# A change to a kernel

A Trainium2 kernel in raw Bass for eight cores. Each change is traced through the code before it is run; then its result is given, and at the end why.

## The inputs

From the reference program:

~~~python
kernel_name = 'mk_dlrm_tower_d1_rec_r8_34e5f5'
~~~

The reference program's inputs, by name, type and shape, before any split over the cores:

~~~text
dense_ctx: float32 [1024, 16]
ids: int32 [1024, 39]
tbl_0: float32 [12500, 16]
tbl_1: float32 [125000, 16]
tbl_2: float32 [1250, 16]
tbl_3: float32 [125000, 16]
tbl_4: float32 [12500, 16]
tbl_5: float32 [125000, 16]
tbl_6: float32 [125000, 16]
tbl_7: float32 [1000, 16]
tbl_8: float32 [1250, 16]
tbl_9: float32 [12500, 16]
tbl_10: float32 [12500, 16]
tbl_11: float32 [1000, 16]
tbl_12: float32 [1000, 16]
tbl_13: float32 [125000, 16]
tbl_14: float32 [125000, 16]
tbl_15: float32 [125000, 16]
tbl_16: float32 [1000, 16]
tbl_17: float32 [125000, 16]
tbl_18: float32 [1250, 16]
tbl_19: float32 [1000, 16]
tbl_20: float32 [125000, 16]
tbl_21: float32 [1000, 16]
tbl_22: float32 [1250, 16]
tbl_23: float32 [12500, 16]
tbl_24: float32 [125000, 16]
tbl_25: float32 [125000, 16]
tbl_26: float32 [1250, 16]
tbl_27: float32 [1000, 16]
tbl_28: float32 [1250, 16]
tbl_29: float32 [12500, 16]
tbl_30: float32 [125000, 16]
tbl_31: float32 [1250, 16]
tbl_32: float32 [125000, 16]
tbl_33: float32 [1000, 16]
tbl_34: float32 [125000, 16]
tbl_35: float32 [1000, 16]
tbl_36: float32 [1000, 16]
tbl_37: float32 [12500, 16]
tbl_38: float32 [12500, 16]
W_top1: float32 [272, 512]
b_top1: float32 [512]
W_top2: float32 [512, 256]
b_top2: float32 [256]
W_top3: float32 [256, 1]
L0_rec_W1: float32 [128, 39, 39]
L0_rec_b1: float32 [128]
L0_rec_W2: float32 [128, 128, 39]
L0_rec_b2: float32 [128]
~~~

## The kernel

This version passes the check below.

~~~python
from contextlib import ExitStack
import numpy as np
import concourse.bass as bass
from concourse import mybir
F32 = mybir.dt.float32
F32R = mybir.dt.float32r
I32 = mybir.dt.int32
U32 = mybir.dt.uint32
U8 = mybir.dt.uint8
ALU = mybir.AluOpType
ACT = mybir.ActivationFunctionType
AX_X = mybir.AxisListType.X
CORES = 8
P = 128
BANK = 512
J = 3
FIRST_TILES = (1, 1, 2)
RING = 5
DVE_BANKS = (2, 5, 8)
def shapes(rows, M, D):
    per_tile = P // D
    tiles = list(FIRST_TILES)
    tiles += [J] * ((rows // per_tile - sum(tiles)) // J)
    gathers = [(n * per_tile + J - 1) // J for n in tiles]
    assert sum(tiles) * per_tile == rows and tiles[-1] == J
    return gathers, tiles
def build(nc, a, y_out_dram):
    M, D, S = a["M"], a["D"], a["S"]
    H1, H2 = a["W_top1"].shape[1], a["W_top2"].shape[1]
    DC = a["dense"].shape[0]
    ROWS = a["dense"].shape[1]
    gathers, tiles = shapes(ROWS, M, D)
    NGR, NT = len(gathers), sum(tiles)
    JM = J * M
    SHIFTS = (M + 1) // 2
    CH = (SHIFTS + J - 1) // J
    LAST_ROWS = (SHIFTS - J * (CH - 1)) * M
    PIECES = [(0, CH // 2), (CH // 2, CH - 1), (CH - 1, CH)]
    NP = len(PIECES)
    MB = BANK // S
    NQ = (M + MB - 1) // MB
    per_tile = P // D
    dve_banks = list(DVE_BANKS)
    act_banks = [q for q in range(NQ) if q not in dve_banks]
    NA, NV = len(act_banks), len(dve_banks)
    gather0 = [sum(gathers[:g]) for g in range(NGR)]
    tile0 = [sum(tiles[:g]) for g in range(NGR)]
    group_of = [g for g in range(NGR) for _ in range(tiles[g])]
    width = [J * n * D for n in gathers]
    used = [n * P for n in tiles]
    WIDE = max(used)
    AB = MB * NA - (MB * NQ - M)
    BLOCKS = AB + 1
    assert act_banks[-1] == NQ - 1 and (NA, NV, AB) == (7, 3, 27)
    assert NQ == 2 * RING and S == P and BANK % used[0] == 0
    FIRST_GATHERS = 12
    GATHERS = {(t, v): 2 if t < 4 and v < 2 else 1 for t in range(8) for v in range(3)}
    def pool_adds(t):
        return 1 if t < 4 else 3
    def pool_steps(t):
        return sum(pool_adds(n) for n in range(t))
    def fold_adds(t):
        return 7 if pool_adds(t) == 1 else 6
    def fold_steps(t):
        return sum(fold_adds(n) for n in range(t))
    def fields(q):
        return range(MB * q, min(MB * q + MB, M))
    def piece_rows(n):
        return JM if n < NP - 1 else LAST_ROWS
    with ExitStack() as ctx:
        def sb(name, shape, dt=F32):
            return ctx.enter_context(nc.sbuf_tensor(name, shape, dt))
        def sem(name):
            return ctx.enter_context(nc.semaphore(name))
        y_bank = ctx.enter_context(nc.psum_tensor("y_bank", [P, RING, BANK], F32))
        x1_bank = ctx.enter_context(nc.psum_tensor("x1_bank", [P, BANK], F32))
        x0_bank = ctx.enter_context(nc.psum_tensor("x0_bank", [P, BANK], F32))
        p2_bank = ctx.enter_context(nc.psum_tensor("p2_bank", [P, BANK], F32))
        circle = [nc.dram_tensor(f"circle{g}", [2 * M, width[g]], F32, kind="Internal").ap() for g in range(NGR)]
        idx_parts = sb("idx_parts", [JM, 2, sum(gathers)], I32)
        sel_raw = sb("sel_raw", [JM, CH + 1, JM], U8)
        sel = sb("sel", [JM, CH + 1, JM], F32R)
        row_mask = sb("row_mask", [JM, J])
        apart = sb("apart", [JM, J, gathers[0] * D])
        apart_high = sb("apart_high", [JM, J, gathers[0] * D], F32R)
        apart_low = sb("apart_low", [JM, J, gathers[0] * D], F32R)
        idx = sb("idx", [JM, sum(gathers)], I32)
        emb = sb("emb", [JM, sum(gathers) * D])
        near = sb("near", [JM, 2, WIDE])
        pairs = sb("pairs", [JM, 2, CH, WIDE])
        w1_parts = sb("w1_parts", [JM, 2, CH, S])
        w1_sum, w1_other = w1_parts[:, 0], w1_parts[:, 1]
        w2_high = sb("w2_high", [P, M * S], F32R)
        w2_low = sb("w2_low", [P, M * S], F32R)
        ident = sb("ident", [M, M])
        row_sum = sb("row_sum", [P, per_tile])
        b1_col = sb("b1_col", [P, 1])
        x0 = sb("x0", [P, 2, J * M])
        x1_full = sb("x1_full", [P, 2, WIDE])
        x1_high = sb("x1_high", [P, 2, WIDE], F32R)
        x1_low = sb("x1_low", [P, 2, WIDE], F32R)
        scaled = sb("scaled", [P, 2, BLOCKS, S])
        w2_raw = sb("w2_raw", [P, M * S])
        x2 = sb("x2", [P, 2, S])
        p1 = sb("p1", [P, ROWS])
        p2 = sb("p2", [P, ROWS])
        dense = sb("dense", [DC, ROWS])
        wt1 = sb("wt1", [P, 2, H1])
        wt1_dense = sb("wt1_dense", [DC, H1])
        wt2 = sb("wt2", [P, H1 // P, H2])
        wt3 = sb("wt3", [P, H2 // P])
        bt1 = sb("bt1", [P, H1 // P])
        bt2 = sb("bt2", [P, H2 // P])
        h1 = sb("h1", [P, H1 // P, ROWS])
        h2 = sb("h2", [P, H2 // P, ROWS])
        y_row = sb("y_row", [1, ROWS])
        idx_in = sem("idx_in")
        idx_ready = sem("idx_ready")
        gathered = [sem(f"gathered{g}") for g in range(NGR)]
        circle_out = [sem(f"circle_out{g}") for g in range(NGR)]
        pairs_in = [sem(f"pairs_in{g}") for g in range(NGR)]
        small_in = sem("small_in")
        w1_in = sem("w1_in")
        sel_in = sem("sel_in")
        sel_rounded = sem("sel_rounded")
        apart_step = sem("apart_step")
        apart_split = sem("apart_split")
        spread = sem("spread")
        near_copied = sem("near_copied")
        w2_in = [sem(f"w2_in{n}") for n in range(NQ // 2)]
        mask_in = sem("mask_in")
        top_in = sem("top_in")
        w1_step = sem("w1_step")
        w2_rounded = sem("w2_rounded")
        w2_split = sem("w2_split")
        paired = sem("paired")
        x0_turned = sem("x0_turned")
        x0_copied = sem("x0_copied")
        l1_done = sem("l1_done")
        x1_rounded = sem("x1_rounded")
        x1_split = sem("x1_split")
        p1_reduced = sem("p1_reduced")
        y_for_act = sem("y_for_act")
        y_for_dve = sem("y_for_dve")
        act_scaled = sem("act_scaled")
        dve_read = sem("dve_read")
        fold_step = sem("fold_step")
        pool_added = sem("pool_added")
        folded = sem("folded")
        p2_summed = sem("p2_summed")
        p2_copied = sem("p2_copied")
        top_sum = sem("top_sum")
        h1_by_act = sem("h1_by_act")
        h1_by_dve = sem("h1_by_dve")
        h2_by_act = sem("h2_by_act")
        h2_by_dve = sem("h2_by_dve")
        y_copied = sem("y_copied")
        y_out = sem("y_out")
        block = ctx.enter_context(nc.Block())
        SMALL = 16 * 5
        TOP = 16 * 7
        CHUNK_BANKS = (CH + 1) * used[0] // BANK
        SUM_AFTER = 1
        h1_banks = [x1_bank[:, 0:ROWS], x0_bank[:, 0:ROWS], y_bank[:, 1, 0:ROWS], y_bank[:, 2, 0:ROWS]]
        h2_banks = [y_bank[:, 0, 0:ROWS], y_bank[:, 3, 0:ROWS]]
        out_bank = y_bank[0:1, RING - 1, 0:ROWS]
        def w2_cols(q):
            return slice(q * BANK, q * BANK + S * len(fields(q)))
        def w2_to_low(engine, q):
            cols = w2_cols(q)
            engine.wait_ge(w2_rounded, q + 1)
            return engine.tensor_tensor(w2_low[:, cols], w2_raw[:, cols], w2_high[:, cols].bitcast(F32), ALU.subtract)
        def bank_blocks(n):
            return slice(MB * n, MB * n + len(fields(act_banks[n])))
        def form_pairs(engine, g, n):
            c0, c1 = PIECES[n]
            rows = piece_rows(n)
            out = pairs[0:rows, g % 2, c0:c1, 0:used[g]]
            if g == 0:
                engine.wait_ge(near_copied, 1)
                engine.wait_ge(spread, CHUNK_BANKS)
                far = y_bank[0:rows, 0:CHUNK_BANKS, :].rearrange("p b n -> p (b n)")
                far = far.rearrange("p (c n) -> p c n", n=used[0])[:, 1 + c0:1 + c1, :]
            else:
                engine.wait_ge(pairs_in[g], 16 * 2 * J)
                far = out
            base = near[0:rows, g % 2, 0:used[g]].unsqueeze(1).to_broadcast([rows, c1 - c0, used[g]])
            return engine.tensor_tensor(out, far, base, ALU.mult)
        IN_FIRST = {"pe": {-1: {5: [0, 1], 6: [2, 3], 7: [4, 5], 8: ["x0", 6]}},
                    "act": {-1: {5: ["maps"]}},
                    "dve": {-1: {1: [0, 1, 2], 2: ["x0", "maps"]}}}
        IN_ONE = {"pe": {-1: {3: [0], 4: [1], 5: [2], 6: [3], 7: [4, 5], 8: ["x0", 6]}},
                  "act": {-1: {5: ["maps"]}},
                  "dve": {-1: {0: [0], 1: [1, 2], 2: ["x0", "maps"]}}}
        IN_TWO = {"pe": {-2: {4: [0], 6: [1], 8: [2], 9: [3]}, -1: {0: ["x0"], 1: [4], 2: [5], 3: [6]}},
                  "act": {-1: {3: ["maps"]}},
                  "dve": {-2: {0: [0], 1: [1], 2: [2]}, -1: {1: ["x0", "maps"]}}}
        IN_THREE = {"pe": {-3: {2: [0], 4: [1], 7: [2]}, -2: {2: [3], 4: [4], 7: [5]}, -1: {0: ["x0"], 2: [6]}},
                    "act": {-1: {3: ["maps"]}},
                    "dve": {-4: {2: [0]}, -3: {2: [1]}, -2: {2: [2]}, -1: {1: ["x0", "maps"]}}}
        PLANS = {1: IN_FIRST, 2: IN_ONE, 3: IN_TWO}
        def planned(engine, t, place):
            found = []
            for g in range(1, NGR):
                plan = PLANS.get(g, IN_THREE)[engine]
                found += [(g, task) for task in plan.get(t - tile0[g], {}).get(place, [])]
            return found
        @block.sync
        def _(sp):
            sp.dma_start(idx_parts[:, :, :], a["idx"]).then_inc(idx_in, 16)
            sp.dma_start(sel_raw[:, :, :], a["sel"]).then_inc(sel_in, 16)
            sp.dma_start(row_mask[:, :], a["row_mask"]).then_inc(mask_in, 16)
            sp.dma_start(ident[:, :], a["ident"]).then_inc(small_in, 16)
            sp.dma_start(b1_col[:, :], a["b1"]).then_inc(small_in, 16)
            sp.dma_start(row_sum[:, :], a["row_sum"]).then_inc(small_in, 16)
            for n in range(2):
                sp.dma_start(scaled[:, n, AB, :], a["b2"].to_broadcast([P, S])).then_inc(small_in, 16)
            for g in range(1, NGR):
                n = gathers[g] * D
                sp.wait_ge(gathered[g], 16 * gathers[g])
                for j in range(J):
                    src = emb[j * M:(j + 1) * M, gather0[g] * D:gather0[g] * D + n]
                    dst = circle[g][:, j * n:(j + 1) * n].rearrange("(r f) c -> f r c", f=M)
                    sp.dma_start(dst, src.unsqueeze(1).to_broadcast([M, 2, n])).then_inc(circle_out[g], 16)
                sp.wait_ge(circle_out[g], 16 * J)
                if g >= 2:
                    sp.wait_ge(l1_done, g - 1)
                    sp.wait_ge(x0_turned, g - 1)
                for j in range(J):
                    chunks = CH if (CH - 1) * J + j < SHIFTS else CH - 1
                    rows = circle[g][j:j + M, 0:used[g]]
                    shifted = bass.AP(rows.tensor, rows.offset,
                                      [[width[g], M], [J * width[g], chunks], [1, used[g]]])
                    sp.dma_start(pairs[j * M:(j + 1) * M, g % 2, 0:chunks, 0:used[g]], shifted).then_inc(pairs_in[g], 16)
                    sp.dma_start(near[j * M:(j + 1) * M, g % 2, 0:used[g]],
                                 circle[g][0:M, 0:used[g]]).then_inc(pairs_in[g], 16)
                if g == 3:
                    sp.dma_start(dense[:, :], a["dense"]).then_inc(top_in, 16)
                    sp.dma_start(wt1_dense[:, :], a["W_top1"][2 * P:2 * P + DC, :]).then_inc(top_in, 16)
                    sp.dma_start(wt1[:, :, :], a["W_top1"][0:2 * P, :].rearrange("(c p) n -> p c n", p=P)).then_inc(top_in, 16)
                    sp.dma_start(wt2[:, :, :], a["W_top2"].rearrange("(c p) n -> p c n", p=P)).then_inc(top_in, 16)
                    sp.dma_start(wt3[:, :], a["W_top3"]).then_inc(top_in, 16)
                    sp.dma_start(bt1[:, :], a["b_top1"]).then_inc(top_in, 16)
                    sp.dma_start(bt2[:, :], a["b_top2"]).then_inc(top_in, 16)
            sp.wait_ge(y_copied, 1)
            sp.dma_start(y_out_dram, y_row[:, :]).then_inc(y_out, 16)
            sp.wait_ge(y_out, 16)
        @block.gpsimd
        def _(pool):
            def gather(begin, end):
                for n in range(begin, end):
                    g = [g for g in range(NGR) if n >= gather0[g]][-1]
                    pool.indirect_dma_start(emb[:, n * D:(n + 1) * D], None, a["table"],
                                            bass.IndirectOffsetOnAxis(ap=idx[:, n:n + 1].bitcast(U32), axis=0)
                                            ).then_inc(gathered[g], 16)
            pool.wait_ge(idx_in, 16)
            pool.tensor_tensor(idx[:, :], idx_parts[:, 0, :], idx_parts[:, 1, :], ALU.add).then_inc(idx_ready, 1)
            pool.wait_ge(idx_ready, 1)
            def add_bank(t, n):
                pool.wait_ge(act_scaled, NA * t + 5 + n)
                if n:
                    pool.wait_ge(pool_added, pool_steps(t) + n)
                pool.tensor_tensor(scaled[:, t % 2, 12:16, :], scaled[:, t % 2, 12:16, :],
                                   scaled[:, t % 2, 16 + 4 * n:20 + 4 * n, :], ALU.add).then_inc(pool_added, 1)
            def add_last(t, n):
                pool.wait_ge(act_scaled, NA * t + 3 + n)
                if n:
                    pool.wait_ge(pool_added, pool_steps(t) + n)
                pool.tensor_tensor(scaled[:, t % 2, 4:8, :], scaled[:, t % 2, 4:8, :],
                                   scaled[:, t % 2, 8 + 4 * n:12 + 4 * n, :], ALU.add).then_inc(pool_added, 1)
            done = FIRST_GATHERS
            gather(0, done)
            for t in range(NT):
                for v in range(NV):
                    pool.wait_ge(y_for_dve, NV * t + v + 1)
                    if v < 2 and t and pool_adds(t - 1) == 3:
                        pool.wait_ge(fold_step, fold_steps(t - 1) + 1 + v)
                        add_bank(t - 1, v + 1)
                    elif v == 2 and t < NT - 1:
                        if t:
                            pool.wait_ge(folded, t)
                        add_bank(t, 0)
                    gather(done, done + GATHERS.get((t, v), 0))
                    done += GATHERS.get((t, v), 0)
            for n in range(3):
                add_last(NT - 1, n)
            assert done == sum(gathers)
        @block.tensor
        def _(pe):
            def turn_x0(g):
                if g == 0:
                    pe.wait_ge(small_in, SMALL)
                    pe.wait_ge(near_copied, 1)
                else:
                    pe.wait_ge(pairs_in[g], 16 * 2 * J)
                    pe.wait_ge(x0_copied, g)
                for u in range(tiles[g]):
                    mm = pe.transpose(x0_bank[:, u * M:(u + 1) * M], near[0:M, g % 2, u * P:(u + 1) * P], ident[:, :])
                mm.then_inc(x0_turned, 1)
            def spread_x0():
                pe.wait_ge(sel_rounded, 1)
                pe.wait_ge(apart_split, 1)
                for c in range(CH + 1):
                    begin = c * used[0] % BANK
                    dst = y_bank[0:JM, c * used[0] // BANK, begin:begin + used[0]]
                    for part, last in (apart_low, False), (apart_high, True):
                        mm = pe.matmul(dst, sel[:, c, :], part[:, :, :].rearrange("p j n -> p (j n)")[:, 0:used[0]],
                                       start=not last, stop=last)
                    if (c + 1) * used[0] % BANK == 0:
                        mm.then_inc(spread, 1)
            def layer1(g, c):
                if c == 0 and g:
                    pe.wait_ge(x1_rounded, g)
                n = [n for n in range(NP) if PIECES[n][0] <= c < PIECES[n][1]][0]
                if c == PIECES[n][0]:
                    pe.wait_ge(paired, NP * g + n + 1)
                rows = piece_rows(n)
                mm = pe.matmul(x1_bank[:, 0:used[g]], w1_sum[0:rows, c, :], pairs[0:rows, g % 2, c, 0:used[g]],
                               start=(c == 0), stop=(c == CH - 1))
                if c == CH - 1:
                    mm.then_inc(l1_done, 1)
            def layer2(t, q):
                g = group_of[t]
                u = t - tile0[g]
                if u == 0 and q == 0:
                    if g == 0:
                        pe.wait_ge(x1_rounded, 1)
                    else:
                        pe.wait_ge(x1_split, g)
                if t == 0:
                    pe.wait_ge(w2_in[q // 2], 16)
                if t == 1:
                    pe.wait_ge(w2_split, q + 1)
                before, n_t = (q - RING, t) if q >= RING else (q + RING, t - 1)
                if n_t >= 0:
                    if before in act_banks:
                        pe.wait_ge(act_scaled, NA * n_t + act_banks.index(before) + 1)
                    else:
                        pe.wait_ge(dve_read, NV * n_t + dve_banks.index(before) + 1)
                n = S * len(fields(q))
                cols = slice(BANK * q, BANK * q + n)
                high = x1_high[:, g % 2, u * P:(u + 1) * P]
                low = x1_low[:, g % 2, u * P:(u + 1) * P]
                dst = y_bank[:, q % RING, 0:n]
                if t == 0:
                    mm = pe.matmul(dst, x1_full[:, 0, 0:P], w2_raw[:, cols], start=True, stop=True)
                else:
                    pe.matmul(dst, low, w2_high[:, cols], start=True, stop=False)
                    pe.matmul(dst, high, w2_low[:, cols], start=False, stop=False)
                    mm = pe.matmul(dst, high, w2_high[:, cols], start=False, stop=True)
                mm.then_inc(y_for_act if q in act_banks else y_for_dve, 1)
            def sum_rows(t):
                pe.wait_ge(folded, t + 1)
                pe.matmul(p2_bank[:, t * per_tile:(t + 1) * per_tile], x2[:, t % 2, :], row_sum[:, :],
                          start=True, stop=True).then_inc(p2_summed, 1)
            spread_x0()
            turn_x0(0)
            pe.wait_ge(w1_step, 2)
            for c in range(CH):
                layer1(0, c)
            for t in range(NT):
                for q in range(NQ):
                    layer2(t, q)
                    for g, task in planned("pe", t, q):
                        if task == "x0":
                            turn_x0(g)
                        else:
                            layer1(g, task)
                    if q == SUM_AFTER and t >= 2:
                        sum_rows(t - 2)
            pe.wait_ge(top_in, TOP)
            pe.wait_ge(p1_reduced, NGR)
            for c in range(H1 // P):
                cols = slice(c * P, (c + 1) * P)
                if c == 2:
                    sum_rows(NT - 2)
                    pe.wait_ge(act_scaled, NA * NT)
                pe.matmul(h1_banks[c], wt1_dense[:, cols], dense[:, :], start=True, stop=False)
                pe.matmul(h1_banks[c], wt1[:, 0, cols], p1[:, :], start=False, stop=False)
            sum_rows(NT - 1)
            pe.wait_ge(p2_copied, 1)
            for c in range(H1 // P):
                cols = slice(c * P, (c + 1) * P)
                pe.matmul(h1_banks[c], wt1[:, 1, cols], p2[:, :], start=False, stop=True).then_inc(top_sum, 1)
            for c in range(H2 // P):
                for k in range(H1 // P):
                    if c == 0:
                        pe.wait_ge(h1_by_dve if k % 2 else h1_by_act, k // 2 + 1)
                    mm = pe.matmul(h2_banks[c], wt2[:, k, c * P:(c + 1) * P], h1[:, k, :], start=(k == 0), stop=(k == H1 // P - 1))
                mm.then_inc(top_sum, 1)
            for k in range(H2 // P):
                pe.wait_ge(h2_by_dve if k % 2 else h2_by_act, k // 2 + 1)
                mm = pe.matmul(out_bank, wt3[:, k:k + 1], h2[:, k, :], start=(k == 0), stop=(k == H2 // P - 1))
            mm.then_inc(top_sum, 1)
        @block.scalar
        def _(act):
            def scale(t, n):
                q, g = act_banks[n], group_of[t]
                u = t - tile0[g]
                if n == 0:
                    if u == 0:
                        act.wait_ge(x0_copied, g + 1)
                    if t >= 2:
                        act.wait_ge(folded, t - 1)
                act.wait_ge(y_for_act, NA * t + n + 1)
                for k, m in enumerate(fields(q)):
                    ins = act.activation(scaled[:, t % 2, MB * n + k, :], y_bank[:, q % RING, k * S:(k + 1) * S],
                                         ACT.Copy, scale=x0[:, g % 2, u * M + m:u * M + m + 1])
                ins.then_inc(act_scaled, 1)
            def first_maps(g):
                act.wait_ge(l1_done, g + 1)
                if g >= 2:
                    act.wait_ge(p1_reduced, g - 1)
                ins = act.activation(x1_full[:, g % 2, 0:used[g]], x1_bank[:, 0:used[g]], ACT.Relu, bias=b1_col[:, 0:1])
                if g == 0:
                    ins.then_inc(x1_rounded, 1)
                    return
                act.activation(x1_high[:, g % 2, 0:used[g]], x1_bank[:, 0:used[g]],
                               ACT.Relu, bias=b1_col[:, 0:1]).then_inc(x1_rounded, 1)
            def w2_to_high(q):
                cols = w2_cols(q)
                act.wait_ge(w2_in[q // 2], 16)
                act.activation(w2_high[:, cols], w2_raw[:, cols], ACT.Copy).then_inc(w2_rounded, 1)
            act.dma_start(w1_parts[:, :, :, :], a["w1"]).then_inc(w1_in, 16)
            act.wait_ge(sel_in, 16)
            act.activation(sel[:, :, :], sel_raw[:, :, :], ACT.Copy).then_inc(sel_rounded, 1)
            act.wait_ge(gathered[0], 16 * gathers[0])
            for n in range(NQ // 2):
                cols = slice(2 * BANK * n, min(2 * BANK * (n + 1), M * S))
                act.dma_start(w2_raw[:, cols], a["w2"][:, cols]).then_inc(w2_in[n], 16)
            act.wait_ge(spread, 1)
            act.activation(near[:, 0, 0:used[0]], y_bank[0:JM, 0, 0:used[0]], ACT.Copy).then_inc(near_copied, 1)
            for q in range(3):
                w2_to_high(q)
            act.wait_ge(small_in, SMALL)
            first_maps(0)
            for q in range(3, 5):
                w2_to_high(q)
            for t in range(NT):
                for n in range(NA):
                    scale(t, n)
                    if t == 0 and n < 5:
                        w2_to_high(5 + n)
                    for g, task in planned("act", t, n):
                        assert task == "maps"
                        first_maps(g)
            act.wait_ge(p2_summed, NT)
            act.activation(p2[:, :], p2_bank[:, 0:ROWS], ACT.Copy).then_inc(p2_copied, 1)
            for c in range(0, H1 // P, 2):
                act.wait_ge(top_sum, c + 1)
                act.activation(h1[:, c, :], h1_banks[c], ACT.Relu, bias=bt1[:, c:c + 1]).then_inc(h1_by_act, 1)
            act.wait_ge(top_sum, H1 // P + 1)
            act.activation(h2[:, 0, :], h2_banks[0], ACT.Relu, bias=bt2[:, 0:1]).then_inc(h2_by_act, 1)
            act.wait_ge(top_sum, H1 // P + H2 // P + 1)
            act.activation(y_row[:, :], out_bank, ACT.Copy).then_inc(y_copied, 1)
        @block.vector
        def _(dve):
            def macs(t, v):
                g, q = group_of[t], dve_banks[v]
                u = t - tile0[g]
                dve.wait_ge(act_scaled, NA * t + v + 1)
                dve.wait_ge(y_for_dve, NV * t + v + 1)
                slot = 0 if t == NT - 1 else MB * v
                if t == NT - 1 and v:
                    dve.wait_ge(dve_read, NV * t + v)
                for n in range(MB):
                    m = MB * q + n
                    mine = scaled[:, t % 2, slot + n, :]
                    ins = dve.scalar_tensor_tensor(out=mine, in0=y_bank[:, q % RING, n * S:(n + 1) * S],
                                                   scalar=x0[:, g % 2, u * M + m:u * M + m + 1], in1=mine,
                                                   op0=ALU.mult, op1=ALU.add)
                ins.then_inc(dve_read, 1)
            def add_blocks(t, first, other, n):
                mine = scaled[:, t % 2, first:first + n, :]
                return dve.tensor_tensor(mine, mine, scaled[:, t % 2, other:other + n, :], ALU.add)
            def fold_early(t):
                dve.wait_ge(dve_read, NV * (t + 1))
                add_blocks(t, 0, 6, 6).then_inc(fold_step, 1)
            def fold_late(t):
                dve.wait_ge(fold_step, fold_steps(t) + 1)
                if pool_adds(t) == 1:
                    dve.wait_ge(act_scaled, NA * (t + 1))
                    add_blocks(t, 0, 20, 6).then_inc(fold_step, 1)
                else:
                    add_blocks(t, 0, 3, 3).then_inc(fold_step, 1)
            def fold_end(t):
                dve.wait_ge(pool_added, pool_steps(t + 1))
                if pool_adds(t) == 1:
                    steps = [(12, 26, 2), (0, 12, 4), (0, 3, 3), (0, 1, 1), (0, 2, 1)]
                else:
                    steps = [(0, 12, 3), (0, 15, 1), (0, 1, 1), (0, 2, 1)]
                for n, (first, other, wide) in enumerate(steps):
                    dve.wait_ge(fold_step, fold_steps(t) + 2 + n)
                    add_blocks(t, first, other, wide).then_inc(fold_step, 1)
                to_map(t, fold_steps(t + 1))
            def fold_last(t):
                dve.wait_ge(pool_added, pool_steps(t + 1))
                dve.wait_ge(act_scaled, NA * t + 6)
                add_blocks(t, 20, 4, 4).then_inc(fold_step, 1)
                dve.wait_ge(dve_read, NV * (t + 1))
                dve.wait_ge(fold_step, fold_steps(t) + 1)
                add_blocks(t, 0, 20, 4).then_inc(fold_step, 1)
                dve.wait_ge(act_scaled, NA * (t + 1))
                for n, (other, wide) in enumerate([(24, 4), (2, 2), (1, 1)]):
                    dve.wait_ge(fold_step, fold_steps(t) + 2 + n)
                    add_blocks(t, 0, other, wide).then_inc(fold_step, 1)
                to_map(t, fold_steps(t) + 5)
            def to_map(t, steps):
                dve.wait_ge(fold_step, steps)
                if t >= 2:
                    dve.wait_ge(p2_summed, t - 1)
                dve.tensor_scalar(x2[:, t % 2, :], scaled[:, t % 2, 0, :], 0.0, None, ALU.max).then_inc(folded, 1)
            def copy_x0(g):
                dve.wait_ge(x0_turned, g + 1)
                if g >= 2:
                    dve.wait_ge(act_scaled, NA * (tile0[g - 2] + tiles[g - 2]))
                dve.tensor_copy(x0[:, g % 2, 0:tiles[g] * M], x0_bank[:, 0:tiles[g] * M]).then_inc(x0_copied, 1)
            def maps_to_low(g):
                dve.wait_ge(x1_rounded, g + 1)
                dve.tensor_tensor(x1_low[:, g % 2, 0:used[g]], x1_full[:, g % 2, 0:used[g]],
                                  x1_high[:, g % 2, 0:used[g]].bitcast(F32), ALU.subtract).then_inc(x1_split, 1)
            def sum_p1(g):
                rows = slice(tile0[g] * per_tile, (tile0[g] + tiles[g]) * per_tile)
                dve.tensor_reduce(p1[:, rows], x1_full[:, g % 2, 0:used[g]].rearrange("p (b d) -> p b d", d=D),
                                  AX_X, ALU.add).then_inc(p1_reduced, 1)
            dve.wait_ge(w1_in, 16)
            dve.memset(w1_other[0:M, 0, :], 0.0).then_inc(w1_step, 1)
            dve.wait_ge(w1_step, 1)
            dve.tensor_tensor(w1_sum, w1_sum, w1_other, ALU.add).then_inc(w1_step, 1)
            dve.wait_ge(mask_in, 16)
            dve.wait_ge(gathered[0], 16 * gathers[0])
            n = gathers[0] * D
            together = emb[:, 0:n].unsqueeze(1).to_broadcast([JM, J, n])
            mask = row_mask[:, :].unsqueeze(2).to_broadcast([JM, J, n])
            dve.tensor_tensor(apart[:, :, :], together, mask, ALU.mult).then_inc(apart_step, 1)
            dve.tensor_tensor(apart_high[:, :, :], together, mask, ALU.mult).then_inc(apart_step, 1)
            dve.wait_ge(apart_step, 2)
            dve.tensor_tensor(apart_low[:, :, :], apart[:, :, :], apart_high[:, :, :].bitcast(F32),
                              ALU.subtract).then_inc(apart_split, 1)
            for n in range(NP):
                form_pairs(dve, 0, n).then_inc(paired, 1)
            copy_x0(0)
            for q in range(4):
                w2_to_low(dve, q).then_inc(w2_split, 1)
            for t in range(NT):
                for v in range(NV):
                    macs(t, v)
                    if t == 0:
                        for q in range(4 + 2 * v, 6 + 2 * v):
                            w2_to_low(dve, q).then_inc(w2_split, 1)
                    for g, task in planned("dve", t, v):
                        if task == "x0":
                            copy_x0(g)
                        elif task == "maps":
                            maps_to_low(g)
                        else:
                            form_pairs(dve, g, task).then_inc(paired, 1)
                    if t and v == 0:
                        fold_late(t - 1)
                    elif t and v == 1:
                        fold_end(t - 1)
                    elif v == 2 and t < NT - 1:
                        fold_early(t)
                if t == tile0[group_of[t]]:
                    sum_p1(group_of[t])
            fold_last(NT - 1)
            for c in range(1, H1 // P, 2):
                dve.wait_ge(top_sum, c + 1)
                dve.tensor_scalar(h1[:, c, :], h1_banks[c], bt1[:, c:c + 1], 0.0,
                                  ALU.add, ALU.max).then_inc(h1_by_dve, 1)
            dve.wait_ge(top_sum, H1 // P + 2)
            dve.tensor_scalar(h2[:, 1, :], h2_banks[1], bt2[:, 1:2], 0.0,
                              ALU.add, ALU.max).then_inc(h2_by_dve, 1)
def kernel(**inputs):
    import concourse.bacc as bacc
    from concourse.bass_utils import run_bass_kernel_spmd
    ids = np.ascontiguousarray(inputs["ids"])
    dense = np.ascontiguousarray(inputs["dense_ctx"])
    W1 = np.ascontiguousarray(inputs["L0_rec_W1"])
    W2 = np.ascontiguousarray(inputs["L0_rec_W2"])
    tables = [np.ascontiguousarray(inputs[f"tbl_{n}"]) for n in range(ids.shape[1])]
    M, D, S = ids.shape[1], tables[0].shape[1], W1.shape[0]
    rows = ids.shape[0] // CORES
    gathers, tiles = shapes(rows, M, D)
    per_tile = P // D
    shifts = (M + 1) // 2
    chunks = (shifts + J - 1) // J
    start = np.cumsum([0] + [t.shape[0] for t in tables[:-1]]).astype(np.int32)
    idx_base = np.ascontiguousarray(np.repeat(np.tile(start, J)[:, None], sum(gathers), axis=1))
    part_h = np.tile(np.arange(M), J)
    part_k = np.repeat(np.arange(J), M)
    h = part_h[:, None] + np.zeros((1, chunks), np.int64)
    k = part_k[:, None] + J * np.arange(chunks)[None, :]
    m = (h + k) % M
    wanted = np.concatenate([part_h[None, :], m.T], axis=0)
    sel = (part_h[:, None, None] == wanted[None, :, :]).astype(np.uint8)
    arrays = {
        "table": np.concatenate(tables, axis=0),
        "sel": sel,
        "row_mask": (part_k[:, None] == np.arange(J)[None, :]).astype(np.float32),
        "w1": np.stack([W1[:, h, m].transpose(1, 2, 0), W1[:, m, h].transpose(1, 2, 0)], axis=1),
        "w2": np.ascontiguousarray(W2.transpose(1, 2, 0)).reshape(S, M * S),
        "ident": np.eye(M, dtype=np.float32),
        "row_sum": np.repeat(np.eye(per_tile, dtype=np.float32), D, axis=0),
        "b1": np.ascontiguousarray(inputs["L0_rec_b1"]).reshape(S, 1),
        "b2": np.ascontiguousarray(inputs["L0_rec_b2"]).reshape(1, S),
        "W_top1": np.ascontiguousarray(inputs["W_top1"]),
        "W_top2": np.ascontiguousarray(inputs["W_top2"]),
        "W_top3": np.ascontiguousarray(np.ascontiguousarray(inputs["W_top3"]).reshape(-1, P).T),
        "b_top1": np.ascontiguousarray(np.ascontiguousarray(inputs["b_top1"]).reshape(-1, P).T),
        "b_top2": np.ascontiguousarray(np.ascontiguousarray(inputs["b_top2"]).reshape(-1, P).T),
    }
    def by_gather(part):
        groups, begin = [], 0
        for n_gathers, n_tiles in zip(gathers, tiles):
            block = part[begin:begin + J * n_gathers].reshape(J, n_gathers, M)
            groups.append(block.transpose(0, 2, 1).reshape(J * M, n_gathers))
            begin += n_tiles * per_tile
        return np.stack([np.concatenate(groups, axis=1), idx_base], axis=1)
    in_maps = []
    for core in range(CORES):
        mine = slice(core * rows, (core + 1) * rows)
        in_maps.append({**arrays, "idx": by_gather(ids[mine]), "dense": np.ascontiguousarray(dense[mine].T)})
    nc = bacc.Bacc("TRN2", target_bir_lowering=False, num_devices=CORES)
    aps = {"M": M, "D": D, "S": S}
    for name, array in in_maps[0].items():
        aps[name] = nc.dram_tensor(f"in_{name}", array.shape, mybir.dt.from_np(array.dtype), kind="ExternalInput").ap()
    out = nc.dram_tensor("y", (1, rows), F32, kind="ExternalOutput").ap()
    build(nc, aps, out)
    res = run_bass_kernel_spmd(nc, [{f"in_{name}": array for name, array in each.items()} for each in in_maps], core_ids=list(range(CORES)))
    return np.concatenate([res.results[c]["y"].reshape(rows, 1) for c in range(CORES)], axis=0)
~~~

## The check

Each version is built for the chip and then run in the instruction-level simulator with its race detector on. The run must end, and the outputs must be finite and agree with the reference within bounds. A version can fail by a data race, a semaphore race, a deadlock, NaN or inf, wrong values, a read of memory that it has not written, or a refusal by the build. The simulator fills memory that was never written with NaN and refuses most reads of bytes that still belong to an earlier tile.

## Change 1, to the kernel above

~~~diff
--- before.py
+++ after.py
@@ -262,12 +262,11 @@
                     pool.wait_ge(pool_added, pool_steps(t) + n)
                 pool.tensor_tensor(scaled[:, t % 2, 12:16, :], scaled[:, t % 2, 12:16, :],
                                    scaled[:, t % 2, 16 + 4 * n:20 + 4 * n, :], ALU.add).then_inc(pool_added, 1)
-            def add_last(t, n):
-                pool.wait_ge(act_scaled, NA * t + 3 + n)
-                if n:
-                    pool.wait_ge(pool_added, pool_steps(t) + n)
+            def add_last(t):
+                pool.wait_ge(folded, t)
+                pool.wait_ge(act_scaled, NA * t + 3)
                 pool.tensor_tensor(scaled[:, t % 2, 4:8, :], scaled[:, t % 2, 4:8, :],
-                                   scaled[:, t % 2, 8 + 4 * n:12 + 4 * n, :], ALU.add).then_inc(pool_added, 1)
+                                   scaled[:, t % 2, 8:12, :], ALU.add).then_inc(pool_added, 1)
             done = FIRST_GATHERS
             gather(0, done)
             for t in range(NT):
@@ -282,8 +281,7 @@
                         add_bank(t, 0)
                     gather(done, done + GATHERS.get((t, v), 0))
                     done += GATHERS.get((t, v), 0)
-            for n in range(3):
-                add_last(NT - 1, n)
+            add_last(NT - 1)
             assert done == sum(gathers)
         @block.tensor
         def _(pe):
@@ -494,15 +492,13 @@
                     add_blocks(t, first, other, wide).then_inc(fold_step, 1)
                 to_map(t, fold_steps(t + 1))
             def fold_last(t):
-                dve.wait_ge(pool_added, pool_steps(t + 1))
-                dve.wait_ge(act_scaled, NA * t + 6)
-                add_blocks(t, 20, 4, 4).then_inc(fold_step, 1)
+                dve.wait_ge(pool_added, pool_steps(t) + 1)
                 dve.wait_ge(dve_read, NV * (t + 1))
-                dve.wait_ge(fold_step, fold_steps(t) + 1)
-                add_blocks(t, 0, 20, 4).then_inc(fold_step, 1)
+                dve.wait_ge(act_scaled, NA * t + 5)
+                add_blocks(t, 0, 12, 8).then_inc(fold_step, 1)
                 dve.wait_ge(act_scaled, NA * (t + 1))
-                for n, (other, wide) in enumerate([(24, 4), (2, 2), (1, 1)]):
-                    dve.wait_ge(fold_step, fold_steps(t) + 2 + n)
+                for n, (other, wide) in enumerate([(20, 8), (4, 4), (2, 2), (1, 1)]):
+                    dve.wait_ge(fold_step, fold_steps(t) + 1 + n)
                     add_blocks(t, 0, other, wide).then_inc(fold_step, 1)
                 to_map(t, fold_steps(t) + 5)
             def to_map(t, steps):
~~~

### Trace

1. The diff, hunk by hunk.
 - Pool, `add_last`: loses the argument `n`. It gains `pool.wait_ge(folded, t)`, its scale wait becomes `NA * t + 3`, and it makes one add, blocks 4..7 += 8..11 of `scaled[:, t % 2]`. The `pool_added` wait goes.
 - Pool, tail: three calls become one, so `pool_added` ends two lower.
 - DVE, `fold_last`: waits `pool_steps(t) + 1`, `dve_read`, then `act_scaled` at `NA * t + 5`. It adds (0, 12, 8), then after all scales (0, 20, 8), (4, 4), (2, 2), (1, 1), stepping `fold_step`.

2. Sizes. S = 128 and BANK = 512, so MB = 4. With NA = 7, NQ = 10 and AB = 27, 28 - (40 - M) = 27 gives M = 39. BLOCKS = 28. `act_banks` is 0, 1, 3, 4, 6, 7, 9. ACT scale n writes blocks 4n..4n+3, and n = 6 writes 24..26, since bank 9 has fields 36..38. Block 27 holds b2, loaded once per half.
 NT is 4 + 3k with k at least 1, because `tiles[-1] == J`. So `pool_adds(NT-1)` is 3. Write T for NT-1.

3. Does the new sum still take every block once? For T, `slot = 0 if t == NT - 1` puts all three DVE banks onto blocks 0..3.
 - Pool: 4..7 gain 8..11.
 - DVE 1: 0..7 gain 12..19.
 - DVE 2: 0..7 gain 20..27, which brings in b2.
 - DVE 3 to 5: 0..3 gain 4..7, then 0..1 gain 2..3, then 0 gains 1.
 All 28 blocks enter exactly once. The top index is 28, equal to BLOCKS, so nothing is out of bounds. No source range overlaps its destination. Only the order of fp32 additions differs from before.

4. Is block 27 intact when it is read? The pool's `add_bank` n = 2 only reads 24..27 and writes 12..15. The early tiles' step (12, 26, 2) reads 26 and 27 and writes 12..13. No ACT scale reaches 27, so b2 is still there.

5. The pool's operands. Blocks 4..11 come from ACT scales n = 1 and 2. Scale n raises `act_scaled` to NA*T + n + 1, so n = 2 gives NA*T + 3, exactly the wait. The increment sits on the last of the four activations, and the Trainium skill's TensorE and PSUM pages state that the ScalarE queue is strict FIFO, so the earlier activations precede it. Could DVE touch 4..11 meanwhile? Its macs for T stay in 0..3 and `fold_early(T)` is skipped by `t < NT - 1`. Closed.

6. The removed pool wait. `pool_added` used to order three chained adds to 4..7; one add has no predecessor on those blocks. The preceding pool adds are `add_bank(T-1, 1)` and `add_bank(T-1, 2)`, in the other half. The skill warns that consecutive Pool instructions are no barrier between Q7 cores, but here no bytes are shared, and the new `folded` wait adds a real order: `fold_end(T-1)` waits `pool_steps(T)`, so the earlier adds have completed.

7. Can `pool.wait_ge(folded, t)` hang? `folded` reaches T when `to_map(T-1)` completes, run from `fold_end(T-1)` after macs v = 1 of tile T. That needs `pool_added >= pool_steps(T)`, whose last two adds the pool issues at v = 0 and v = 1 of tile T, before its tail. Those wait on `fold_steps(T-1) + 1` (from `fold_early(T-1)`) and `+ 2` (from `fold_late(T-1)` at v = 0 of T). DVE does not wait for `add_last` before `fold_last`. At v = 2 of T the pool waits only for `y_for_dve`, which PE supplies. No cycle.

8. The count DVE now waits for. `add_bank(T, 0)` is not issued, since `t < NT - 1` fails, so after tile T-1 `pool_added` stands at `pool_steps(T)` and the single add raises it to `pool_steps(T) + 1`. The wait matches. No other line waits on `pool_steps(NT)`: `fold_end` stops at T-1. Could another increment meet DVE's wait? Earlier adds total only `pool_steps(T)`, so only `add_last` can.

9. The first `fold_last` add covers 0..7 and 12..19.
 - Blocks 0..3: macs v = 2 raises `dve_read` to NV*(T+1), waited for.
 - Blocks 4..7: the pool wait above.
 - Blocks 12..19: scales n = 3 and 4, reached at NA*T + 5, waited for.
 It has no `fold_step` wait. Is that a gap? The last DVE folds of this half belong to T-2, and `to_map(T-1)` already waited for all steps up to `fold_steps(T)`. ACT's reuse of the half waited `folded` at T-1. Ordered.

10. The chained steps. Add 1 makes `fold_step` = F + 1, with F = `fold_steps(T)`. The loop waits F + 1, F + 2, F + 3, F + 4 and raises to F + 5; `to_map` waits F + 5. Each same-engine read of fresh bytes therefore has its semaphore, which the skill's VectorE page requires because the DRAIN does not make it safe. The (0, 20, 8) add follows `act_scaled` at NA*(T+1), covering 20..26.

11. Downstream. `to_map(T)` waits `p2_summed` at T-1, met by `sum_rows(T-2)` at q = 1 of tile T. `folded` becomes NT, which `sum_rows(NT-1)` awaits. The reuse of `y_bank` slots 0 and 3 as `h2_banks` relied on `dve_read` being complete through this chain; `fold_last` still waits `dve_read` before `folded`, so that order survives.

12. Operands: all SBUF, fp32, starting at partition 0, so a Pool `tensor_tensor` and DVE two-input adds are legal and no two inputs lie in different quadrants.

13. Weighing. No fault was found. The riskiest new access is DVE's wide first add over 4..7 while the pool may still be adding there; `dve.wait_ge(pool_added, pool_steps(t) + 1)` closes it with the exact count. The forecast is a pass.

Verdict before the run: it passes the check (chance of passing: 95 in 100).

### Result

The version passed the check. It also gave the right result on a Trainium2 chip.

## Why change 1 passed

A near version failed with a data race:

~~~text
RaceCondition: Single-core race (core 0)
READ(scaled) without proper synchronization with prior op WRITE(scaled) which is Activation instruction #449, but this READ is only synchronized with Activation instructions through #448.
Prior Instruction I-1905 : ACT Activation wait:S[y_for_act]>=109 out=[dt.float32@scaled_set+5120:[[7168, 128], [1, 128]]] in=[dt.float32@y_bank_set+2048:[[2560, 128], [1, 128]], 0, dt.float32@x0_set+94:[[234, 128], [1, 1]], 0] func=ActivationFunctionType.Copy 
[cut]
~~~

From that version to this one:

~~~diff
--- before.py
+++ after.py
@@ -495,4 +495,5 @@
                 dve.wait_ge(pool_added, pool_steps(t) + 1)
                 dve.wait_ge(dve_read, NV * (t + 1))
+                dve.wait_ge(act_scaled, NA * t + 5)
                 add_blocks(t, 0, 12, 8).then_inc(fold_step, 1)
                 dve.wait_ge(act_scaled, NA * (t + 1))
~~~

The place where it could most easily break is the first add in `fold_last`, `add_blocks(t, 0, 12, 8)`, which reads blocks 12..19 while ScalarE may still be writing them. They come from scales n = 3 and 4, so the line that keeps it right is `dve.wait_ge(act_scaled, NA * t + 5)`.

The near version lacks that one line. The waits left to it are the pool's `NA * t + 3`, reached through `pool_added`, and DVE's own `dve_read`, whose last macs also wait `act_scaled` at NA * t + 3. Both stop after scale n = 2, block 11.

The message fits. Offset 5120 is half 1, block 12, since 5120 / 128 = 40 = 28 + 12. `y_bank` offset 2048 is slot 4, bank 4, which is n = 3. `S[y_for_act]>=109` is 7 * 15 + 3 + 1, so the tile is 15, the last of 16. ACT #449 is then the first activation of scale n = 3, and #448, just before it in the code, the last of n = 2. The part of the message shown does not print the reader, but in the code only `add_blocks(t, 0, 12, 8)` reads block 12 of that half after this write.

The rule, from the code and the message: a read of what another engine wrote needs a wait whose count covers its last producer. Blocks 20..26 have theirs in `NA * (t + 1)`, blocks 4..7 in `pool_steps(t) + 1`; block 27 is loaded by a DMA that ScalarE waits for with `act.wait_ge(small_in, SMALL)` before its first scale.

The trace in hindsight. The forecast was right. Step 9 decided it: blocks 12..19 come from scales n = 3 and 4, "reached at NA*T + 5, waited for", which is the line the near version lacks. Recounted: 28 blocks each enter once, `fold_step` rises five times to meet `fold_steps(t) + 5`, and one pool add meets `pool_steps(t) + 1`. Step 13 named blocks 4..7 as the riskiest access; the near run shows that 12..19, closed in step 9, is where a missing line raced. The passing result settles the hang asked about in step 7 for this run, and the chip run agrees with it.

To carry over. When a fold is widened to read more blocks in one add, list the producer of every block in the source range and check that the highest count waited for covers the last of them; waits inherited through another engine may stop short.
